# A change to a kernel

A Trainium2 kernel in raw Bass. Each change is traced through the code before it is run; then its result is given, and at the end why.

## The inputs

From the reference program:

~~~python
kernel_name = 'mk_macaron_d1_jaxref_r4_5a853a'
_drawn_inputs = setup_inputs
def setup_inputs(seed: int=0):
    np.random.seed(seed)
    _w = jnp.asarray
    def _L0_attn_setup():
        import jax, jax.numpy as jnp
        import numpy as np
        B, S, D, H = (2, 512, 256, 16)
        HD = D // H
        key = jax.random.key(seed)
        ks = jax.random.split(key, 5)
        return {'x': jax.random.normal(ks[0], (B, S, D), dtype=jnp.float32), 'qkv_w': jax.random.normal(ks[1], (3 * D, D), dtype=jnp.float32) * (1.0 / np.sqrt(D)), 'qkv_b': jax.random.normal(ks[2], (3 * D,), dtype=jnp.float32) * 0.02, 'proj_w': jax.random.normal(ks[3], (D, D), dtype=jnp.float32) * (1.0 / np.sqrt(D)), 'proj_b': jax.random.normal(ks[4], (D,), dtype=jnp.float32) * 0.02}
    _L0_attn_in = _L0_attn_setup()
    def _L0_ffn_setup():
        import jax, jax.numpy as jnp
        import numpy as np
        TOP_K = 4
        CAP_FACTOR = 4
        def swiglu(x, w1, w2, w3):
            return jax.nn.silu(x @ w1) * (x @ w3) @ w2
        key = jax.random.key(seed)
        ks = jax.random.split(key, 8)
        B, S, D, H, E = (2, 512, 256, 128, 32)
        Hs = 2 * H
        sd = lambda *sh: 1.0 / np.sqrt(sh[-2])
        x = jax.random.normal(ks[0], (B, S, D), dtype=jnp.float32)
        Wg = jax.random.normal(ks[1], (D, E), dtype=jnp.float32) * (1.0 / np.sqrt(D))
        W1 = jax.random.normal(ks[2], (E, D, H), dtype=jnp.float32) * (1.0 / np.sqrt(D))
        W3 = jax.random.normal(ks[3], (E, D, H), dtype=jnp.float32) * (1.0 / np.sqrt(D))
        W2 = jax.random.normal(ks[4], (E, H, D), dtype=jnp.float32) * (1.0 / np.sqrt(H))
        Ws1 = jax.random.normal(ks[5], (D, Hs), dtype=jnp.float32) * (1.0 / np.sqrt(D))
        Ws3 = jax.random.normal(ks[6], (D, Hs), dtype=jnp.float32) * (1.0 / np.sqrt(D))
        Ws2 = jax.random.normal(ks[7], (Hs, D), dtype=jnp.float32) * (1.0 / np.sqrt(Hs))
        return {'x': x, 'Wg': Wg, 'W1': W1, 'W2': W2, 'W3': W3, 'Ws1': Ws1, 'Ws2': Ws2, 'Ws3': Ws3}
    _L0_ffn_in = _L0_ffn_setup()
    _d = {'L0_attn_x': _L0_attn_in['x'], 'L0_attn_qkv_w': _L0_attn_in['qkv_w'], 'L0_attn_qkv_b': _L0_attn_in['qkv_b'], 'L0_attn_proj_w': _L0_attn_in['proj_w'], 'L0_attn_proj_b': _L0_attn_in['proj_b'], 'L0_ffn_Wg': _L0_ffn_in['Wg'], 'L0_ffn_W1': _L0_ffn_in['W1'], 'L0_ffn_W2': _L0_ffn_in['W2'], 'L0_ffn_W3': _L0_ffn_in['W3'], 'L0_ffn_Ws1': _L0_ffn_in['Ws1'], 'L0_ffn_Ws2': _L0_ffn_in['Ws2'], 'L0_ffn_Ws3': _L0_ffn_in['Ws3']}
    _x0 = _d['L0_attn_x']
    _d['L0_attn_x'] = jax.random.normal(jax.random.fold_in(jax.random.key(seed), 1), (1, 4096, 256), dtype=_x0.dtype)
    del _x0
    return _d
def setup_inputs(seed=0):
    import zlib
    import numpy as np
    out = dict(_drawn_inputs(seed))
    spreads = {}
    factors = {'L0_attn_proj_b': 3.162}
    for name, (base, spread) in spreads.items():
        noise = np.random.default_rng([zlib.crc32(name.encode()), seed]).standard_normal(out[name].shape)
        drawn = base * np.exp(spread * noise) if base else spread * noise
        out[name] = jnp.asarray(drawn.astype(out[name].dtype))
    for name, factor in factors.items():
        out[name] = (out[name] * factor).astype(out[name].dtype)
    return out
~~~

## The kernel

This version passes the check below. Parts that the changes do not touch are left out, as marked.

~~~python
import numpy as np
import concourse.bass as bass
from concourse import mybir
from contextlib import ExitStack
F32 = mybir.dt.float32
BF16 = mybir.dt.bfloat16
F16 = mybir.dt.float16
I32 = mybir.dt.int32
ACT = mybir.ActivationFunctionType
ALU = mybir.AluOpType
AX = mybir.AxisListType.X
P = 128
T = 4096
D = 256
DC = D // P
NT = T // P
E = 32
H = 128
HS = 256
HSC = HS // P
# ... lines 21 to 27 left out
BLK = 512
NB = T // BLK
TPB = BLK // P
NH = 16
HD = D // NH
SCALE = HD ** -0.5
NPART = 2
NSHIFT = 3
SHIFT_ROW = 2 * HD
# ... lines 37 to 39 left out
HALF_ROWS = P // 2
EARLY = 4
# ... lines 42 to 50 left out
    def sem(name):
        if name not in made:
            made[name] = nc.alloc_semaphore(f"{stage}_{name}")
        return made[name]
# ... lines 55 to 57 left out
        self.eng, self.sem, self.n, self.base = eng, sem, 0, 0
# ... lines 59 to 76 left out
def skewed(eng, count, unroll, step, beside=None):
    first = 2
# ... lines 79 to 84 left out
    rounds = (count - 2 - first) // unroll
# ... lines 86 to 92 left out
def carried(eng, seen):
    eng.sem_inc(seen, 1)
def has(j, d, count):
    return 0 <= j + d < count if isinstance(j, int) else True
def build(nc, a, out):
    ctx = ExitStack()
    with ctx:
        sem = semaphores(nc, "k", None)
        def sb(name, shape, dt, c=ctx):
            return c.enter_context(nc.sbuf_tensor(name, shape, dt))
# ... lines 103 to 108 left out
        part_d = dram("part_d", (NPART, 2 * D, T), F16)
        shift_d = dram("shift_d", (NSHIFT, NH, T), F16)
        head_d = dram("head_d", (NB, D, BLK), F32)
# ... lines 112 to 114 left out
        X = RA[:, :].rearrange("p (t d) -> p t d", t=NT)
        XNT = RB[:, :].rearrange("p (b c q) -> p b c q", b=NB, c=DC)
        spare = WE[:, :, :].rearrange("p e w -> p (e w)")
        V = spare[:, 0:NT * D].rearrange("p (t d) -> p t d", t=NT)
        ops = spare[:, NT * D:2 * NT * D].bitcast(F16).rearrange("p (n t) -> p n t", n=4)
        hd_early = ops[:, 0:2, :].rearrange("p n t -> p (n t)").bitcast(F32).rearrange("p (b c q) -> p b c q", b=EARLY, c=DC)
        hd_in = [sem(f"hd{b}") for b in range(NB)]
# ... lines 122 to 151 left out
    sb, pb = env["sb"], env["pb"]
# ... lines 153 to 155 left out
        sem = semaphores(nc, f"f{L}", keep)
        pair_slot = sb(f"pair_slot{L}", [P, NT, TOPK], I32, keep)
        pair_weight = sb(f"pair_weight{L}", [P, NW, TOPK], F32, keep)
        room = sb(f"ws{L}", [P, 2 * DC * HS + HSC * D], F32, keep)
# ... lines 160 to 176 left out
def route(nc, a, L, sem, sb, pb, X, XNT, WE, env, ident, xn_d, slot_token, tile_expert, pair_slot,
          A2, TW, slot8, room):
    U = 4
    GROUPS = ((0, 8), (8, 8), (16, 8), (24, 4), (28, 4))
    CENTRE, SCALED, LATER, EVICT, LOGITS = 6, 7, 9, 10, 11
    SOFTMAX = {start + count + LOGITS: n for n, (start, count) in enumerate(GROUPS)}
    SLOTS = NT + LOGITS + 5
    hd, hd_early, hd_in, pwt, head_d = XNT, env["hd_early"], env["hd_in"], env["pwt"], env["head_d"]
    with ExitStack() as c:
# ... lines 186 to 244 left out
        with nc.Block() as block:
# ... lines 246 to 264 left out
            def _(pool):
                own = Chain(pool, sem("pool"))
# ... lines 267 to 290 left out
                        pool.wait_ge(sem("turned"), t - U + 1)
# ... lines 292 to 318 left out
                        act.wait_ge(sem("turned"), t + 1)
# ... lines 320 to 325 left out
                            act.wait_ge(sem("turned"), t - U + 1)
# ... lines 327 to 336 left out
                        act.activation(SC[:, group(n), :], SC[:, group(n), :], ACT.Exp).then_inc(sem("exped"), 1)
# ... lines 338 to 371 left out
                    last.then_inc(sem("turned"), 1)
# ... lines 373 to 417 left out
            def _(v):
                own = Chain(v, sem("dve"))
# ... lines 420 to 425 left out
                        v.wait_ge(env["sem"](f"x_in{t // TPB}"), 16)
# ... lines 427 to 436 left out
                def inverse(b):
# ... lines 438 to 440 left out
                def chosen(n, at):
                    start, count = GROUPS[n]
                    w = group(n)
                    if at == 0:
                        scores = by_tile(psL[n % 2][:, 0:count * E])
# ... lines 446 to 449 left out
                        v.wait_ge(sem("exped"), n + 1)
# ... lines 451 to 531 left out
def experts(nc, a, L, sem, sb, pb, WE, ident, xn_d, pair_d, slot_token, tile_expert,
            slot_key, slot_weight, slot8, pair_weight, ws1, ws3, ws2, env):
    U = 4
    gathered = [env["sem"](f"gathered{u}") for u in range(U)]
    with ExitStack() as c:
        LAPS = 4
        index = sb(f"index{L}", [P, LAPS, U], I32, c)
# ... lines 539 to 547 left out
        psO = [pb(f"psO{i}_{L}", [P, D], F32, c) for i in range(2)]
        with nc.Block() as block:
# ... lines 550 to 604 left out
            def _(v):
                def weigh(i, u):
                    one = [P, TOPK, E]
                    key, weight = (ap[:, bass.ds(i, 1), :].to_broadcast(one) for ap in (slot_key, slot_weight))
                    if u == 0:
                        v.tensor_tensor(match[:, 0, :, :], key,
                                        slot8[:, bass.ds(i, 1), 0:TOPK].rearrange("p a k -> p (a k)").unsqueeze(2).to_broadcast(one),
                                        ALU.is_equal).then_inc(sem("matched"), 1)
                    elif u == 1:
                        v.wait_ge(sem("matched"), i + 1)
                        v.scalar_tensor_tensor(match[:, 1, :, :], match[:, 0, :, :], 0.5, weight, ALU.mult, ALU.mult).then_inc(sem("weighted"), 1)
                    elif u == 2:
                        v.wait_ge(sem("weighted"), i + 1)
                        v.tensor_reduce(pair_weight[:, bass.ds(i, 1), :].rearrange("p a k -> p (a k)"), match[:, 1, :, :], AX, ALU.add)\
                         .then_inc(sem("summed"), 1)
                    else:
                        v.wait_ge(sem("summed"), i + 1)
# ... lines 622 to 630 left out
                def turned(j):
# ... lines 632 to 651 left out
            def _(act):
                for u in range(U):
                    act.sem_inc(sem(f"stored{u}"), 16)
                def step(j, s, lap):
                    if has(j, 1, NJ):
                        act.wait_ge(sem("up"), j + 2)
                        if has(j, -1, NJ):
                            act.wait_ge(sem("hid_ready"), j)
                        act.activation(gate[:, (s + 1) % 2, :], psH[(s + 1) % 2][:, 0:P], ACT.Silu).then_inc(sem("gated"), 1)
                    if has(j, -1, NJ):
                        act.wait_ge(sem("down"), j)
                        act.wait_ge(sem(f"stored{(s - 1) % U}"), lap(-1) * 16 + 16)
                        act.activation(ob[:, (s - 1) % U, :], psO[(s - 1) % 2][:, :], ACT.Copy).then_inc(sem("ob_ready"), 1)
# ... lines 665 to 677 left out
def combine(nc, a, L, sem, sb, pb, X, XNT, pair_d, pair_slot, pair_weight, ws1, ws3, ws2, env):
# ... lines 679 to 682 left out
    y_in = [env["sem"](f"rows_in{s}") for s in range(AHEAD)]
    with ExitStack() as c:
# ... lines 685 to 690 left out
        def row(s):
# ... lines 692 to 709 left out
                    carried(pool, sem("seen_pool"))
# ... lines 711 to 786 left out
def attention(nc, a, env):
    sem, sb, pb = env["heads_sem"], env["sb"], env["pb"]
    X, V, ops, spare, ident = env["X"], env["V"], env["ops"], env["spare"], env["ident"]
    part_d, shift_d, head_d = env["part_d"], env["shift_d"], env["head_d"]
    Q, K = [ops[:, 2 * r, :] for r in range(2)], [ops[:, 2 * r + 1, :] for r in range(2)]
# ... lines 792 to 810 left out
def combine_project(nc, a, f_sem, sb, pb, X, XNT, pair_d, pair_slot, pair_weight, ws1, ws3, ws2, ident, env):
    AHEAD = 4
    YS = AHEAD * TOPK
    NE = 2 * D // P
    NQ, NW = 3 * D // P, 4 * D // P
    ORDER = (6, 7, 4, 5, 0, 1, 2, 3)
    QB = 3
    LAG = TPB + 3
    SLOTS = NT + LAG + 1
    y_in = [env["sem"](f"y_in{s}") for s in range(YS)]
    sem = env["heads_sem"]
    V, ops, spare, norms = env["V"], env["ops"], env["spare"], env["norms"]
    Q, K = [ops[:, 2 * r, :] for r in range(2)], [ops[:, 2 * r + 1, :] for r in range(2)]
# ... lines 824 to 828 left out
    part_d, shift_d = env["part_d"], env["shift_d"]
# ... lines 830 to 836 left out
    with ExitStack() as c:
# ... lines 838 to 849 left out
        square = sb("square", [P, NE, BLK], BF16, c)
# ... lines 851 to 873 left out
        with nc.Block() as block:
            @block.sync
            def _(sp):
# ... lines 877 to 884 left out
                for r in range(2):
                    for n in range(2):
                        at = n * HALF_ROWS + SHIFT_ROW
# ... lines 888 to 928 left out
                    carried(pool, f_sem("seen_pool"))
# ... lines 930 to 938 left out
            def _(pe):
# ... lines 940 to 967 left out
                    last.then_inc(sem("turned"), 1)
# ... lines 969 to 977 left out
                def bank(b, i):
# ... lines 979 to 1016 left out
                for s in range(SLOTS):
                    now, past = projecting(s), projecting(s - TPB)
# ... lines 1019 to 1039 left out
            def _(act):
# ... lines 1041 to 1045 left out
                def turned(b, pair):
                    act.wait_ge(sem("turned"), 2 * b + pair + 1)
# ... lines 1048 to 1075 left out
                for s in range(SLOTS):
                    now, past = projecting(s), projecting(s - TPB)
# ... lines 1078 to 1101 left out
                def shifted(half):
# ... lines 1103 to 1106 left out
                    for h in range(2):
                        at = h * HALF_ROWS + SHIFT_ROW + 1
# ... lines 1109 to 1118 left out
            def _(v):
                own = Chain(v, sem("dve"))
# ... lines 1121 to 1148 left out
                            v.wait_ge(sem("turned"), 2 * (b - 1) + u // 2 + 1)
# ... lines 1150 to 1168 left out
                balance_weights(v, own.link, raw, bias, square_sum, span, expo_i, expo_f, power, sem("w_scaled"))
                v.wait_ge(sem("vbias"), 16)
                v.tensor_copy(vwide, vbias[:, :].unsqueeze(2).to_broadcast([P, DC, P])).then_inc(sem("vwide"), 1)
# ... lines 1172 to 1175 left out
                v.tensor_tensor(out_bias[:, :], psV[:, :], out_bias[:, :], ALU.add).then_inc(sem("out_bias"), 1)
                for s in range(SLOTS):
                    now, past = projecting(s), projecting(s - TPB)
# ... lines 1179 to 1184 left out
                    if s < NT and s % TPB == TPB - 1:
                        w = slice(s - TPB + 1, s + 1)
                        v.wait_ge(sem("aggregated"), s + 1)
                        v.tensor_scalar(var[:, w], mv[:, w, 1], EPS, None, ALU.add).then_inc(sem("var"), 1)
                    if s % TPB == 0 and 1 <= s // TPB <= NB:
                        normalised(s // TPB - 1)
                    if past is not None and past[1] == 0:
                        longest(past[0])
                    if now is not None:
                        split(*now)
                own.link(v.tensor_reduce(far[:, :], key_norm[:, :], AX, ALU.max))
                v.tensor_scalar(far[:, :], far[:, :], 1.1 / 4, None, ALU.mult).then_inc(sem("far"), 1)
                own.link(v.tensor_reduce(mean_f[:, :], key_sum[:, :, :], AX, ALU.add))
                own.link(v.tensor_scalar(mean_f[:, :], mean_f[:, :], 1.0 / T, None, ALU.mult))
                v.tensor_tensor(mean_sq[:, :], mean_f[:, :], mean_f[:, :], ALU.mult).then_inc(sem("mean_sq"), 1)
                v.wait_ge(sem("mean_in"), 1)
                own.mark(v.tensor_reduce(long[:, :], query_norm[:, :], AX, ALU.max))
                own.link(v.tensor_copy(key_mean[:, :], psV[0:NH, 0:1]))
                v.tensor_scalar(low[:, :], long[:, :], key_mean[:, :], 1.1, ALU.mult, ALU.mult).then_inc(sem("far"), 1)
                v.wait_ge(sem("bounded"), 2)
                v.tensor_tensor(worst[:, :], most[:, :], below[:, :], ALU.add).then_inc(sem("worst"), 1)
                v.wait_ge(sem("worst_row"), 1)
                own.link(v.tensor_reduce(worst1[:, :], psV[0:1, 0:NH], AX, ALU.max))
                own.link(v.tensor_scalar(safe[:, :], worst1[:, :], LIMIT, None, ALU.is_le))
def head_parts(sp, dst, base, part_d, first, order, signal, tokens=slice(0, T)):
    for row, part in zip((0, HD, LAST_ROW), order):
        sp.dma_start(dst[base + row:base + row + HD, tokens], part_d[part, bass.ds(first, HD), tokens]).then_inc(signal, 16)
def load_parts(sp, Qr, Kr, part_d, pair, signal, tokens=slice(0, T)):
    for n in range(2):
        h = pair * 2 + n
        head_parts(sp, Qr, n * HALF_ROWS, part_d, h * HD, (0, 1, 0), signal, tokens)
        head_parts(sp, Kr, n * HALF_ROWS, part_d, h * HD + D, (0, 0, 1), signal, tokens)
def load_shift(sp, Qr, shift_d, pair, signal):
    for n in range(2):
        at = n * HALF_ROWS + SHIFT_ROW
        sp.dma_start(Qr[at:at + NSHIFT, :], shift_d[:, bass.ds(pair * 2 + n, 1), :].rearrange("a h t -> (a h) t"))\
          .then_inc(signal, 16)
def exact_shift(nc, sem, sb, pb, ident, safe, part_d, shift_d, first_q):
    HALF = T // 2
    with ExitStack() as c:
        ops = sb("exact_ops", [P, 2, T], F16, c)
# ... lines 1226 to 1230 left out
        psS = [pb(f"psSx{i}", [P, HALF], F32, c) for i in range(2)]
        with nc.Block() as block:
            @block.sync
            def _(sp):
                ok = sp.value_load(safe[0:1, 0:1], min_val=0, max_val=1)
                with sp.If(ok < 1):
                    with sp.Fori(0, NH) as h:
                        sp.wait_ge(sem("x_free"), h + 1)
                        carried(sp, sem("x_seen_sp"))
                        head_parts(sp, ops[:, 0, :], 0, part_d, h * HD, (0, 1, 0), sem("x_ops"))
                        head_parts(sp, ops[:, 1, :], 0, part_d, h * HD + D, (0, 0, 1), sem("x_ops"))
                        sp.wait_ge(sem("x_split"), h + 1)
                        carried(sp, sem("x_seen_sp"))
                        sp.dma_start(shift_d[:, bass.ds(h, 1), :].rearrange("a h (t p) -> (h t) a p", p=P), parts[:, :, :])\
                          .then_inc(sem("x_shift"), 16)
                        sp.wait_ge(sem("x_shift"), h * 16 + 16)
                        carried(sp, sem("x_seen_sp"))
                    load_shift(sp, first_q, shift_d, 0, sem("x_first"))
                    sp.wait_ge(sem("x_first"), 32)
            @block.tensor
            def _(pe):
                ok = pe.value_load(safe[0:1, 0:1], min_val=0, max_val=1)
                with pe.If(ok < 1):
                    pe.wait_ge(sem("x_blank"), 2)
                    pe.sem_inc(sem("x_free"), 1)
                    with pe.Fori(0, NH) as h:
                        pe.wait_ge(sem("x_ops"), h * (16 * 6) + 16 * 6)
                        carried(pe, sem("x_seen_pe"))
                        with pe.Fori(0, NT) as t:
                            for n in range(2):
                                pe.wait_ge(sem("x_read"), (h * NT + t) * 2 + (n + 1))
                                carried(pe, sem("x_seen_pe"))
                                for b in range(HALF // BLK):
                                    last = pe.matmul(psS[n][:, b * BLK:(b + 1) * BLK], ops[0:ROWS, 0, bass.ds(t * P, P)],
                                                     ops[0:ROWS, 1, n * HALF + b * BLK:n * HALF + (b + 1) * BLK],
# ... lines 1266 to 1268 left out
                        pe.transpose(psS[0][0:NT, 0:P], most[:, :], ident[:, :]).then_inc(sem("x_turned"), 1)
                        pe.sem_inc(sem("x_free"), 1)
            @block.vector
            def _(v):
                ok = v.value_load(safe[0:1, 0:1], min_val=0, max_val=1)
                with v.If(ok < 1):
                    for n in range(2):
                        v.memset(ops[SHIFT_ROW:LAST_ROW, n, :], 0.0).then_inc(sem("x_blank"), 1)
                    v.sem_inc(sem("x_read"), 2)
                    with v.Fori(0, NH) as h:
                        with v.Fori(0, NT) as t:
                            for n in range(2):
                                k = (h * NT + t) * 2 + n
                                v.wait_ge(sem("x_scores"), k + 1)
                                v.tensor_reduce(half[:, bass.ds(t, 1), n], psS[n][:, :], AX, ALU.max).then_inc(sem("x_read"), 1)
# ... lines 1284 to 1286 left out
                        v.tensor_copy(high[:, :], psS[0][0:NT, 0:P]).then_inc(sem("x_copied"), 1)
                        v.wait_ge(sem("x_copied"), h * 4 + 1)
                        v.tensor_scalar(parts[:, 0, :], high[:, :], 1.0 / STEP0, None, ALU.mult).then_inc(sem("x_copied"), 1)
                        v.wait_ge(sem("x_copied"), h * 4 + 2)
                        v.scalar_tensor_tensor(rest[:, :], parts[:, 0, :], -STEP0, high[:, :], ALU.mult, ALU.add)\
                         .then_inc(sem("x_copied"), 1)
                        v.wait_ge(sem("x_copied"), h * 4 + 3)
                        v.tensor_copy(parts[:, 1, :], rest[:, :]).then_inc(sem("x_copied"), 1)
                        v.wait_ge(sem("x_copied"), h * 4 + 4)
                        v.tensor_tensor(parts[:, 2, :], rest[:, :], parts[:, 1, :], ALU.subtract).then_inc(sem("x_split"), 1)
                        v.wait_ge(sem("x_shift"), h * 16 + 16)
def attend(nc, sem, sb, pb, Q, K, V, X, RB, series_room, room, out_bias, part_d, shift_d,
# ... lines 1299 to 1612 stand in the diff
def kernel(**inputs):
    import concourse.bacc as bacc
    from concourse.bass_utils import run_bass_kernel_spmd
    nc = bacc.Bacc("TRN2", target_bir_lowering=False, num_devices=1)
    arrays, aps = {}, {}
    for short, name in NAMES.items():
        v = np.ascontiguousarray(inputs[name])
        arrays[f"in_{short}"] = v
        aps[short] = nc.dram_tensor(f"in_{short}", v.shape, mybir.dt.from_np(v.dtype), kind="ExternalInput").ap()
    out = nc.dram_tensor("out_x", (1, T, D), F32, kind="ExternalOutput").ap()
    build(nc, aps, out)
    return run_bass_kernel_spmd(nc, [arrays], core_ids=[0]).results[0]["out_x"]
~~~

## The check

Each version is built for the chip and then run in the instruction-level simulator with its race detector on. The run must end, and the outputs must be finite and agree with the reference within bounds. A version can fail by a data race, a semaphore race, a deadlock, NaN or inf, wrong values, a read of memory that it has not written, or a refusal by the build. The simulator fills memory that was never written with NaN and refuses most reads of bytes that still belong to an earlier tile.

## Change 1, to the kernel above

~~~diff
--- before.py
+++ after.py
@@ -1299,314 +1299,281 @@
            head_d, hd_early, hd_in):
     KT = NT
     QG = 4
-    BOTH = 2 * QG
     PAIRS = NH // 2
+    GROUPS = PAIRS * QG
     HALF = 2 * BLK
-    SPLIT, WHOLE = 29, (30, 31)
-    SPLIT_AT = 32
-    KEPT = tuple((kt, h) for kt in range(SPLIT_AT // 2) for h in range(2)) + ((SPLIT, 0),) \
-        + tuple((kt, h) for kt in range(SPLIT_AT // 2, SPLIT) for h in range(2))
-    SERIES = ((SPLIT, 1),) + tuple((kt, h) for kt in WHOLE for h in range(2))
-    CHUNKS, DCHUNKS, SETS = len(KEPT), len(SERIES), 4
-    DUNITS = 2 * DCHUNKS
-    BODY = BOTH * CHUNKS
+    KEPT = KT - 3
+    CHUNKS = 2 * KEPT
+    DUETS, DUNITS = 3, 6
+    READS = 2 * DUNITS
+    UNITS = GROUPS * CHUNKS
     HELD = 3
     RING = 8
     LAG = 2
-    START = 5
-    DIVERT_AT = (10, 12, 14, 16, 19, 22, 26, 30, 34, 42)
-    WEIGH_AT = {kt: KEPT.index((kt, 1)) + LAG for kt in range(SPLIT)}
-    WEIGH_AT.update({SPLIT: 37, 30: 52, 31: CHUNKS + 4})
-    LATE = tuple(kt for kt in sorted(WEIGH_AT, key=WEIGH_AT.get) if WEIGH_AT[kt] >= CHUNKS)
-    ORDER = tuple(sorted(WEIGH_AT, key=lambda kt: WEIGH_AT[kt] % CHUNKS))
-    SCALED = KT - DCHUNKS // 2
-    CREDIT = KT
     LOADS = 14
     LOG2E = 1.4426950408889634
     LOWEST = -127.0 * 2 ** 23
     MANTISSA, EXPONENT, ONE, FLIP = 0x007FFFFF, 0x7F800000, 0x3F800000, 0x40000000
-    LEAD = 0.0009387883043495351
-    TERMS = (265.3877942593623, 188.4105889553094, 57.43304343677408, 20.582234962657083, -0.21226445643765277)
-    def hold(m):
-        return 1 if m % BODY == BODY - 1 else m % BODY % HELD
-    def held_before(m):
-        return [p for p in range(m - 2 * HELD, m) if hold(p) == hold(m)][-1]
-    def at(g, kt, h):
-        return g * CHUNKS + KEPT.index((kt, h))
+    LEAD = 3.430155814350824e-05
+    TERMS = (7317.71252, 1325.56323, 38.7851540, 3.73876140)
+    FIRST_DIVERTS = (0, 2, 4, 6)
+    DIVERTS = (5, 8, 11, 14, 17, 21, 25, 29, 34, 38, 42, 46)
+    LATER_DIVERTS = (8, 11, 13, 16, 19, 22, 26, 30, 34, 38, 42, 46)
+    def order(g):
+        at = (12, 21, 30) if g == 0 else (7, 18, 29)
+        kts = list(range(KEPT))
+        for n, x in zip(at, range(DUETS)):
+            kts.insert(n, KEPT + x)
+        return kts
+    def weigh_slot(g, n):
+        kt = order(g)[n]
+        slot = (33 * KT + 10 * n * CHUNKS) // (10 * KT)
+        return max(slot, 2 * kt + LAG) if kt < KEPT else slot
     def weighed(g, kt):
-        return (g + (kt in LATE)) * KT + ORDER.index(kt) + 1 + CREDIT
+        return g * KT + order(g).index(kt) + 1
+    def diverts(g):
+        now = [(slot, g, d) for d, slot in enumerate(FIRST_DIVERTS)] if g == 0 else []
+        slots = LATER_DIVERTS if g == 0 else DIVERTS
+        for k, slot in enumerate(slots):
+            if k + 4 < READS:
+                now.append((slot, g, k + 4))
+            elif g + 1 < GROUPS:
+                now.append((slot, g + 1, k + 4 - READS))
+        return now
     with ExitStack() as c:
-        values = sb("values", [P, 2, 2, KT + 1, 2 * HD], F32, c)
+        values = sb("values", [P, 2, 2, KT, 2 * HD], F32, c)
         sums = sb("sums", [P, BLK], F32, c)
         turned = sb("turned_sums", [P, BLK], F32, c)
         inverse = sb("inverse", [P, BLK // 32], F32, c)
-        scaled = [sb(f"scaled{k}", [P, HALF], I32, c)[:, :] for k in range(SETS)]
+        scaled = [sb(f"scaled{k}", [P, HALF], I32, c)[:, :] for k in range(4)]
         series = [sb(f"series{k}", [P, HALF], F32, c)[:, :] for k in range(2)] \
             + [series_room[:, k * HALF:(k + 1) * HALF] for k in range(2)]
-        fraction = [room[:, k * HALF:(k + 1) * HALF] for k in range(SETS)]
+        square = [room[:, k * HALF:(k + 1) * HALF] for k in range(2)]
         probs = [RB[:, n * HALF:(n + 1) * HALF] for n in range(RING)]
         psS = [pb(f"psS{i}", [P, HALF], F32, c) for i in range(HELD)]
         psO = [pb(f"psO_{i}", [P, BLK], F32, c) for i in range(2)]
-        def rounds(eng, body):
-            with eng.Fori(0, PAIRS // 2 - 1) as r:
-                body(r, False)
-            body(PAIRS // 2 - 1, True)
         with nc.Block() as block:
             @block.gpsimd
             def _(pool):
                 for r in range(2):
                     for n in range(2):
-                        pool.memset(values[:, r, n, 0:SCALED, 0:HD], 1.0).then_inc(sem("value_ones"), 1)
-                        pool.memset(values[:, r, n, SCALED:, 0:HD], LEAD).then_inc(sem("value_ones"), 1)
+                        pool.memset(values[:, r, n, 0:KEPT, 0:HD], 1.0).then_inc(sem("value_ones"), 1)
+                        pool.memset(values[:, r, n, KEPT:, 0:HD], LEAD).then_inc(sem("value_ones"), 1)
                 for b in range(NB):
                     pool.tensor_tensor(X[:, b * TPB:(b + 1) * TPB, :], X[:, b * TPB:(b + 1) * TPB, :],
                                        out_bias[:, :].unsqueeze(1).to_broadcast([P, TPB, D]), ALU.add).then_inc(sem("biased"), 1)
                 pool.wait_ge(sem("biased"), NB)
-                def body(r2, last):
-                    for g in range(BOTH):
-                        if g % QG == QG - 1 and not last:
-                            r = g // QG
-                            pool.wait_ge(sem("pv"), r2 * (BOTH * KT) + weighed(g, WHOLE[1]))
-                            carried(pool, sem("seen_pool"))
-                            for n in range(2):
-                                head = bass.ds((r2 * 4 + (2 * r + 4 + n)) * HD, HD)
-                                pool.tensor_copy(values[:, r, n, 0:SCALED, HD:], V[:, 0:SCALED, head]).then_inc(sem("filled"), 1)
-                                pool.tensor_copy(values[:, r, n, SCALED:, HD:], V[:, SPLIT:, head]).then_inc(sem("copied"), 1)
-                            pool.wait_ge(sem("copied"), r2 * 4 + (2 * r + 2))
-                            carried(pool, sem("seen_pool"))
-                            for n in range(2):
-                                pool.tensor_scalar(values[:, r, n, SCALED:, HD:], values[:, r, n, SCALED:, HD:], LEAD, None, ALU.mult)\
-                                    .then_inc(sem("filled"), 1)
-                rounds(pool, body)
+                for pair in range(2, PAIRS):
+                    pool.wait_ge(sem("pv"), (pair - 1) * QG * KT)
+                    for n in range(2):
+                        head = slice((pair * 2 + n) * HD, (pair * 2 + n + 1) * HD)
+                        pool.tensor_copy(values[:, pair % 2, n, 0:KEPT, HD:], V[:, 0:KEPT, head]).then_inc(sem("filled"), 1)
+                        pool.tensor_scalar(values[:, pair % 2, n, KEPT:, HD:], V[:, KEPT:, head], LEAD, None, ALU.mult)\
+                            .then_inc(sem("filled"), 1)
             @block.sync
             def _(sp):
-                for r in range(2):
-                    if r == 0:
-                        sp.sem_inc(sem("ops0"), 16 * LOADS)
-                    else:
-                        load_parts(sp, Q[r], K[r], part_d, r, sem(f"ops{r}"))
-                        load_shift(sp, Q[r], shift_d, r, sem(f"ops{r}"))
-                def body(r2, last):
-                    for r in range(2):
-                        for q in range(QG):
-                            g = r2 * (2 * QG) + (r * QG + q)
-                            if last and r == 1 and q == 1:
-                                sp.wait_ge(sem("scored"), r2 * BODY + BODY // 2)
-                            if last and r == 1 and 1 <= q <= EARLY // 2:
-                                sp.wait_ge(sem("o_stored"), 16 * 4 * (g + 1))
-                                for b in (2 * q - 2, 2 * q - 1):
-                                    sp.dma_start(hd_early[:, b, :, :], head_d[b, :, :].rearrange("(c p) q -> p c q", p=P))\
-                                      .then_inc(hd_in[b], 16)
-                            sp.wait_ge(sem("weighted"), g + 1)
-                            carried(sp, sem("seen_sp"))
-                            for j in range(4):
-                                sp.dma_start(head_d[2 * q + j // 2, bass.ds((r2 * 4 + (2 * r + j % 2)) * HD, HD), :],
-                                             sums[32 * j + HD:32 * j + 2 * HD, :]).then_inc(sem("o_stored"), 16)
-                        if not last:
-                            sp.wait_ge(sem("scored"), r2 * BODY + BODY // 2 * (r + 1))
-                            carried(sp, sem("seen_sp"))
-                            load_parts(sp, Q[r], K[r], part_d, r2 * 2 + (2 + r), sem(f"ops{r}"))
-                            load_shift(sp, Q[r], shift_d, r2 * 2 + (2 + r), sem(f"ops{r}"))
-                rounds(sp, body)
-                sp.wait_ge(sem("o_stored"), 16 * 4 * (PAIRS * QG + 1))
+                sp.sem_inc(sem("ops0"), 16 * LOADS)
+                load_parts(sp, Q[1], K[1], part_d, 1, sem("ops1"))
+                load_shift(sp, Q[1], shift_d, 1, sem("ops1"))
+                for pair in range(PAIRS):
+                    r = pair % 2
+                    for q in range(QG):
+                        g = pair * QG + q
+                        if pair == PAIRS - 1 and 1 <= q <= EARLY // 2:
+                            if q == 1:
+                                sp.wait_ge(sem("scored"), (PAIRS - 1) * QG * CHUNKS)
+                            sp.wait_ge(sem("o_stored"), 16 * 4 * g)
+                            for b in (2 * q - 2, 2 * q - 1):
+                                sp.dma_start(hd_early[:, b, :, :], head_d[b, :, :].rearrange("(c p) q -> p c q", p=P))\
+                                  .then_inc(hd_in[b], 16)
+                        sp.wait_ge(sem("weighted"), g + 1)
+                        for j in range(4):
+                            sp.dma_start(head_d[2 * q + j // 2, (pair * 2 + j % 2) * HD:(pair * 2 + j % 2 + 1) * HD, :],
+                                         sums[32 * j + HD:32 * j + 2 * HD, :]).then_inc(sem("o_stored"), 16)
+                    if pair + 2 < PAIRS:
+                        sp.wait_ge(sem("scored"), (pair + 1) * QG * CHUNKS)
+                        load_parts(sp, Q[r], K[r], part_d, pair + 2, sem(f"ops{r}"))
+                        load_shift(sp, Q[r], shift_d, pair + 2, sem(f"ops{r}"))
+                sp.wait_ge(sem("o_stored"), 16 * 4 * GROUPS)
             @block.tensor
             def _(pe):
-                pe.sem_inc(sem("pv"), CREDIT)
+                def operands(g):
+                    pair = g // QG
+                    pe.wait_ge(sem(f"ops{pair % 2}"), (pair // 2 + 1) * (16 * LOADS))
                 def score(ps, g, kt, j):
                     r, q = g // QG % 2, g % QG
                     rows = slice(j % 2 * HALF_ROWS, j % 2 * HALF_ROWS + ROWS)
                     first = (2 * q + j // 2) * BLK
                     return pe.matmul(ps, K[r][rows, kt * P:(kt + 1) * P], Q[r][rows, first:first + BLK], start=True, stop=True)
-                def scores(r2, m):
-                    g, i = m // CHUNKS, m % CHUNKS
-                    kt, h = KEPT[i]
-                    if i == 0 and g % QG == 0:
-                        pe.wait_ge(sem(f"ops{g // QG % 2}"), (r2 + g // BOTH) * (16 * LOADS) + 16 * LOADS)
+                def scores(m):
+                    g, i = divmod(m, CHUNKS)
+                    kt, h = divmod(i, 2)
+                    if i == 0 and g == 0:
+                        operands(g)
                     if m >= HELD:
-                        pe.wait_ge(sem("exped"), r2 * BODY + (held_before(m) + 1))
+                        pe.wait_ge(sem("exped"), m - HELD + 1)
                     for n in range(2):
-                        last = score(psS[hold(m)][:, n * BLK:(n + 1) * BLK], g, kt, 2 * h + n)
+                        last = score(psS[m % HELD][:, n * BLK:(n + 1) * BLK], g, kt, 2 * h + n)
                     last.then_inc(sem("scored"), 1)
-                def divert(r2, g, d):
-                    kt, h = SERIES[d // 2]
-                    if d == 0:
-                        pe.wait_ge(sem("o_out"), r2 * BOTH + (g + 1))
+                def divert(g, d):
+                    unit, n = divmod(d, 2)
+                    if d == 0 and g % QG == 0 and g > 0:
+                        operands(g)
+                    if d == 4 and g > 0:
+                        pe.wait_ge(sem("o_out"), g)
+                    if g * READS + d > 0:
+                        pe.wait_ge(sem("d_read"), g * READS + d)
+                    bank = psO[1] if g == 0 else psO[g % 2] if d < 4 else psO[(g + 1) % 2]
+                    score(bank[:, :], g, KEPT + unit // 2, 2 * (unit % 2) + n).then_inc(sem("d_scored"), 1)
+                def weigh(g, kt):
+                    pair = g // QG
+                    r = pair % 2
+                    if kt == 0:
+                        if g > 0:
+                            pe.wait_ge(sem("d_read"), g * READS + 4)
+                        if g % QG == 0:
+                            pe.wait_ge(sem("filled"), 4 * pair + 4)
+                    if kt < KEPT:
+                        pe.wait_ge(sem("exped"), g * CHUNKS + 2 * kt + 2)
                     else:
-                        pe.wait_ge(sem("d_read"), r2 * (BOTH * DUNITS) + (g * DUNITS + d + 1))
-                    score(psO[(g + 1) % 2][:, :], g, kt, 2 * h + d % 2).then_inc(sem("d_scored"), 1)
-                def weigh(r2, g, kt):
-                    r = g // QG % 2
-                    if kt == 0:
-                        pe.wait_ge(sem("d_read"), r2 * (BOTH * DUNITS) + (g * DUNITS + 1))
-                        if g % QG == 0:
-                            pe.wait_ge(sem("filled"), (r2 + g // BOTH) * 8 + (4 * r + 4))
-                    for h in (1, 0):
-                        if (kt, h) in KEPT:
-                            pe.wait_ge(sem("exped"), r2 * BODY + (at(g, kt, h) + 1))
-                            break
-                    for h in (1, 0):
-                        if (kt, h) in SERIES:
-                            pe.wait_ge(sem("d_exped"), r2 * (BOTH * DCHUNKS) + (g * DCHUNKS + SERIES.index((kt, h)) + 1))
-                            break
+                        pe.wait_ge(sem("d_exped"), g * DUNITS + 2 * (kt - KEPT) + 2)
                     for j in range(4):
                         h, w = j // 2, slice(j % 2 * BLK, (j % 2 + 1) * BLK)
-                        if (kt, h) in KEPT:
-                            row, weights = kt, probs[at(g, kt, h) % RING][:, w]
+                        if kt < KEPT:
+                            weights = probs[(g * CHUNKS + 2 * kt + h) % RING][:, w]
                         else:
-                            row = SCALED + kt - SPLIT
-                            weights = series[(g * DCHUNKS + SERIES.index((kt, h))) % SETS][:, w]
-                        last = pe.matmul(psO[g % 2][32 * j:32 * (j + 1), :], values[:, r, j % 2, row, :], weights,
-                                         start=(kt == 0), stop=(kt == WHOLE[1]))
+                            weights = series[(g * DUETS + kt - KEPT) % 2 * 2 + h][:, w]
+                        last = pe.matmul(psO[g % 2][32 * j:32 * (j + 1), :], values[:, r, j % 2, kt, :], weights,
+                                         start=(kt == 0), stop=(kt == order(g)[-1]))
                     last.then_inc(sem("pv"), 1)
-                def slot(r2, m, last):
-                    g, i = m // CHUNKS, m % CHUNKS
-                    if m + LAG < BODY or not last:
-                        scores(r2, m + LAG)
-                    if i in DIVERT_AT:
-                        divert(r2, g, DIVERT_AT.index(i))
-                    for kt in ORDER:
-                        if WEIGH_AT[kt] % CHUNKS == i:
-                            if kt not in LATE:
-                                weigh(r2, g, kt)
-                            elif g >= 1:
-                                weigh(r2, g - 1, kt)
-                            else:
-                                pe.sem_inc(sem("pv"), 1)
-                def body(r2, last):
-                    for m in range(START, BODY + (0 if last else START)):
-                        slot(r2, m, last)
-                    if last:
-                        for kt in LATE:
-                            weigh(r2, BOTH - 1, kt)
                 for m in range(LAG):
-                    scores(0, m)
+                    scores(m)
                 pe.wait_ge(sem("value_ones"), 8)
-                for m in range(START):
-                    slot(0, m, False)
-                rounds(pe, body)
+                for g in range(GROUPS):
+                    at = diverts(g)
+                    own = [(weigh_slot(g, n), kt) for n, kt in enumerate(order(g))]
+                    before = [(weigh_slot(g - 1, n) - CHUNKS, kt) for n, kt in enumerate(order(g - 1))] if g else []
+                    for i in range(CHUNKS):
+                        m = g * CHUNKS + i
+                        if m + LAG < UNITS:
+                            scores(m + LAG)
+                        for slot, dg, d in at:
+                            if slot == i:
+                                divert(dg, d)
+                        for slot, kt in before:
+                            if slot == i:
+                                weigh(g - 1, kt)
+                        for slot, kt in own:
+                            if slot == i:
+                                weigh(g, kt)
+                for slot, kt in own:
+                    if slot >= CHUNKS:
+                        weigh(GROUPS - 1, kt)
             @block.scalar
             def _(act):
-                def body(r2, last):
-                    for m in range(BODY):
-                        act.wait_ge(sem("scored"), r2 * BODY + (m + 1))
-                        g, (kt, h) = (m - RING) // CHUNKS, KEPT[(m - RING) % CHUNKS]
-                        if h == 0:
-                            act.wait_ge(sem("pv"), r2 * (BOTH * KT) + weighed(g, kt))
-                        act.activation(probs[m % RING], psS[hold(m)][:, :], ACT.Exp, scale=SCALE).then_inc(sem("exped"), 1)
-                rounds(act, body)
+                for m in range(UNITS):
+                    act.wait_ge(sem("scored"), m + 1)
+                    if m >= RING and m % 2 == 0:
+                        g, i = divmod(m - RING, CHUNKS)
+                        act.wait_ge(sem("pv"), weighed(g, i // 2))
+                    act.activation(probs[m % RING], psS[m % HELD][:, :], ACT.Exp, scale=SCALE).then_inc(sem("exped"), 1)
             @block.vector
             def _(v):
-                def fill(r):
+                def fill(pair):
                     for n in range(2):
-                        head = slice((r * 2 + n) * HD, (r * 2 + n + 1) * HD)
-                        v.tensor_copy(values[:, r, n, 0:SCALED, HD:], V[:, 0:SCALED, head]).then_inc(sem("filled"), 1)
-                        v.tensor_scalar(values[:, r, n, SCALED:, HD:], V[:, SPLIT:, head], LEAD, None, ALU.mult)\
+                        head = slice((pair * 2 + n) * HD, (pair * 2 + n + 1) * HD)
+                        v.tensor_copy(values[:, pair, n, 0:KEPT, HD:], V[:, 0:KEPT, head]).then_inc(sem("filled"), 1)
+                        v.tensor_scalar(values[:, pair, n, KEPT:, HD:], V[:, KEPT:, head], LEAD, None, ALU.mult)\
                          .then_inc(sem("filled"), 1)
-                def buffers(g, x):
-                    k = (g * DCHUNKS + x) % SETS
-                    return scaled[k], fraction[k], series[k]
-                def read(r2, g, d):
-                    v.wait_ge(sem("d_scored"), r2 * (BOTH * DUNITS) + (g * DUNITS + d + 1))
-                    v.tensor_scalar(buffers(g, d // 2)[0][:, d % 2 * BLK:(d % 2 + 1) * BLK], psO[(g + 1) % 2][:, :],
+                def at(g, u):
+                    return (g * DUETS + u // 2) % 2 * 2 + u % 2
+                def read(g, d):
+                    u, n = divmod(d, 2)
+                    bank = psO[1] if g == 0 else psO[g % 2] if d < 4 else psO[(g + 1) % 2]
+                    v.wait_ge(sem("d_scored"), g * READS + d + 1)
+                    before = g * DUNITS + u - 3
+                    if n == 0 and before > 0:
+                        v.wait_ge(sem("d_exped"), before)
+                    v.tensor_scalar(scaled[at(g, u)][:, n * BLK:(n + 1) * BLK], bank[:, :],
                                     SCALE * LOG2E * 2 ** 23, LOWEST, ALU.mult, ALU.max).then_inc(sem("d_read"), 1)
-                def bits(r2, g, x):
-                    scaled_x, fraction_x, series_x = buffers(g, x)
-                    v.wait_ge(sem("d_read"), r2 * (BOTH * DUNITS) + (g * DUNITS + 2 * x + 3))
-                    v.tensor_scalar(fraction_x.bitcast(I32), scaled_x, MANTISSA, ONE, ALU.bitwise_and, ALU.bitwise_or)\
-                     .then_inc(sem(f"poly{x}"), 1)
-                def powers(r2, g, x):
-                    scaled_x, fraction_x, series_x = buffers(g, x)
-                    v.tensor_scalar(scaled_x, scaled_x, EXPONENT, FLIP, ALU.bitwise_and, ALU.bitwise_xor)\
-                     .then_inc(sem(f"poly{x}"), 1)
-                def after(r2, g, x, n):
-                    v.wait_ge(sem(f"poly{x}"), r2 * (BOTH * 6) + (g * 6 + n))
-                def first(r2, g, x):
-                    scaled_x, fraction_x, series_x = buffers(g, x)
-                    after(r2, g, x, 1)
-                    if x == SETS:
-                        v.wait_ge(sem("pv"), r2 * (BOTH * KT) + weighed(g, SPLIT))
-                    v.scalar_tensor_tensor(series_x, fraction_x, TERMS[4], fraction_x, ALU.add, ALU.mult).then_inc(sem(f"poly{x}"), 1)
-                def middle(r2, g, n, x):
-                    scaled_x, fraction_x, series_x = buffers(g, x)
-                    after(r2, g, x, n + 2)
-                    v.scalar_tensor_tensor(series_x, series_x, TERMS[4 - n], fraction_x, ALU.add, ALU.mult).then_inc(sem(f"poly{x}"), 1)
-                def ending(r2, g, x):
-                    scaled_x, fraction_x, series_x = buffers(g, x)
-                    after(r2, g, x, 6)
-                    v.scalar_tensor_tensor(series_x, series_x, TERMS[0], scaled_x.bitcast(F32), ALU.add, ALU.mult)\
-                     .then_inc(sem("d_exped"), 1)
-                def exponentials(r2, g):
-                    bits(r2, g, 0)
-                    read(r2, g, 2)
-                    powers(r2, g, 0)
-                    read(r2, g, 3)
-                    first(r2, g, 0)
-                    bits(r2, g, 1)
-                    powers(r2, g, 1)
-                    read(r2, g, 4)
-                    first(r2, g, 1)
-                    middle(r2, g, 1, 0)
-                    read(r2, g, 5)
-                    middle(r2, g, 1, 1)
-                    middle(r2, g, 2, 0)
-                    middle(r2, g, 2, 1)
-                    read(r2, g, 6)
-                    middle(r2, g, 3, 0)
-                    middle(r2, g, 3, 1)
-                    ending(r2, g, 0)
-                    ending(r2, g, 1)
-                    read(r2, g, 7)
-                    for x in (2, 3):
-                        bits(r2, g, x)
-                        powers(r2, g, x)
-                    for x in (2, 3):
-                        first(r2, g, x)
-                    read(r2, g, 8)
-                    middle(r2, g, 1, 2)
-                    middle(r2, g, 1, 3)
-                    middle(r2, g, 2, 2)
-                    read(r2, g, 9)
-                    middle(r2, g, 2, 3)
-                    middle(r2, g, 3, 2)
-                    middle(r2, g, 3, 3)
-                    ending(r2, g, 2)
-                    ending(r2, g, 3)
-                    bits(r2, g, 4)
-                    powers(r2, g, 4)
-                    first(r2, g, 4)
-                    for n in (1, 2, 3):
-                        middle(r2, g, n, 4)
-                    ending(r2, g, 4)
+                def bits(g, u):
+                    k = at(g, u)
+                    v.wait_ge(sem("d_read"), g * READS + 2 * u + 2)
+                    n = g * DUETS + u // 2
+                    if n >= 2:
+                        v.wait_ge(sem("pv"), weighed((n - 2) // DUETS, KEPT + (n - 2) % DUETS))
+                    v.tensor_scalar(series[k].bitcast(I32), scaled[k], MANTISSA, ONE, ALU.bitwise_and, ALU.bitwise_or)\
+                     .then_inc(sem(f"poly{u}"), 1)
+                    v.tensor_scalar(scaled[k], scaled[k], EXPONENT, FLIP, ALU.bitwise_and, ALU.bitwise_xor)\
+                     .then_inc(sem(f"poly{u}"), 1)
+                def squares(g, u):
+                    v.wait_ge(sem(f"poly{u}"), 5 * g + 1)
+                    v.scalar_tensor_tensor(square[u % 2], series[at(g, u)], TERMS[3], series[at(g, u)], ALU.add, ALU.mult)\
+                     .then_inc(sem(f"poly{u}"), 1)
+                def fourths(g, u):
+                    v.wait_ge(sem(f"poly{u}"), 5 * g + 3)
+                    v.scalar_tensor_tensor(series[at(g, u)], square[u % 2], TERMS[2], square[u % 2], ALU.add, ALU.mult)\
+                     .then_inc(sem(f"poly{u}"), 1)
+                def sixths(g, u):
+                    v.wait_ge(sem(f"poly{u}"), 5 * g + 4)
+                    v.scalar_tensor_tensor(series[at(g, u)], series[at(g, u)], TERMS[1], square[u % 2], ALU.add, ALU.mult)\
+                     .then_inc(sem(f"poly{u}"), 1)
+                def ending(g, u):
+                    v.wait_ge(sem(f"poly{u}"), 5 * g + 5)
+                    v.scalar_tensor_tensor(series[at(g, u)], series[at(g, u)], TERMS[0], scaled[at(g, u)].bitcast(F32),
+                                           ALU.add, ALU.mult).then_inc(sem("d_exped"), 1)
                 by_query = turned[:, :].rearrange("p (b j) -> p b j", j=2 * HD)
-                v.sem_inc(sem("o_stored"), 16 * 4)
-                v.sem_inc(sem("o_out"), 1)
-                v.sem_inc(sem("d_read"), 1)
-                for r in range(2):
-                    fill(r)
-                for d in range(2):
-                    read(0, 0, d)
-                def body(r2, last):
-                    for g in range(BOTH):
-                        now = r2 * BOTH + g
-                        more = not last or g + 1 < BOTH
-                        exponentials(r2, g)
-                        v.wait_ge(sem("pv"), r2 * (BOTH * KT) + (weighed(g, WHOLE[1]) if more else BOTH * KT + len(LATE) + CREDIT))
-                        carried(v, sem("seen_v"))
-                        v.transpose(turned[:, :], psO[g % 2][:, :]).then_inc(sem("o_out"), 1)
-                        v.wait_ge(sem("o_out"), now + 2)
-                        v.reciprocal(inverse[:, :], by_query[:, :, 0]).then_inc(sem("inverted"), 1)
-                        if more:
-                            read(r2, g + 1, 0)
-                        v.wait_ge(sem("inverted"), now + 1)
-                        v.tensor_tensor(by_query[:, :, HD:], by_query[:, :, HD:],
-                                        inverse[:, :].unsqueeze(2).to_broadcast([P, BLK // 32, HD]), ALU.mult).then_inc(sem("divided"), 1)
-                        if more:
-                            read(r2, g + 1, 1)
-                        v.wait_ge(sem("o_stored"), now * (16 * 4) + 16 * 4)
-                        carried(v, sem("seen_v"))
-                        v.wait_ge(sem("divided"), now + 1)
-                        v.transpose(sums[:, :], turned[:, :]).then_inc(sem("weighted"), 1)
-                rounds(v, body)
+                def normalise(g):
+                    v.wait_ge(sem("pv"), (g + 1) * KT)
+                    v.transpose(turned[:, :], psO[g % 2][:, :]).then_inc(sem("o_out"), 1)
+                    v.wait_ge(sem("o_out"), g + 1)
+                    v.reciprocal(inverse[:, :], by_query[:, :, 0]).then_inc(sem("inverted"), 1)
+                    v.wait_ge(sem("inverted"), g + 1)
+                    v.tensor_tensor(by_query[:, :, HD:], by_query[:, :, HD:],
+                                    inverse[:, :].unsqueeze(2).to_broadcast([P, BLK // 32, HD]), ALU.mult).then_inc(sem("divided"), 1)
+                    if g >= 1:
+                        v.wait_ge(sem("o_stored"), 16 * 4 * g)
+                    v.wait_ge(sem("divided"), g + 1)
+                    v.transpose(sums[:, :], turned[:, :]).then_inc(sem("weighted"), 1)
+                def opening(g):
+                    for u in range(2):
+                        bits(g, u)
+                    for u in range(2):
+                        squares(g, u)
+                    for u in range(2):
+                        fourths(g, u)
+                def duet(g, u, after):
+                    for step in (squares, fourths, sixths, ending):
+                        if after is not None:
+                            read(*after.pop(0))
+                        step(g, u)
+                        step(g, u + 1)
+                for pair in range(2):
+                    fill(pair)
+                for d in range(4):
+                    read(0, d)
+                opening(0)
+                for g in range(GROUPS):
+                    if g:
+                        normalise(g - 1)
+                    read(g, 4)
+                    for u in range(2):
+                        sixths(g, u)
+                    read(g, 5)
+                    for u in range(2):
+                        ending(g, u)
+                    read(g, 6)
+                    bits(g, 2)
+                    read(g, 7)
+                    bits(g, 3)
+                    duet(g, 2, [(g, d) for d in range(8, READS)])
+                    for u in (4, 5):
+                        bits(g, u)
+                    more = g + 1 < GROUPS
+                    duet(g, 4, [(g + 1, d) for d in range(4)] if more else None)
+                    if more:
+                        opening(g + 1)
+                normalise(GROUPS - 1)
 NAMES = {"x": "L0_attn_x", "qkv_w": "L0_attn_qkv_w", "qkv_b": "L0_attn_qkv_b", "proj_w": "L0_attn_proj_w",
          "proj_b": "L0_attn_proj_b", "Wg": "L0_ffn_Wg", "W1": "L0_ffn_W1", "W2": "L0_ffn_W2", "W3": "L0_ffn_W3",
          "Ws1": "L0_ffn_Ws1", "Ws2": "L0_ffn_Ws2", "Ws3": "L0_ffn_Ws3"}
~~~

### Trace

1. Hunks, in order.
- Constants: KEPT = 29, CHUNKS = 58, GROUPS = 32, UNITS = 1856, DUNITS = 6, READS = 12. The polynomial is new.
- `order`, `weigh_slot`, `diverts` are new; `weighed` keeps its name and returns a new count.
- Buffers: `values` loses a row, `square` (2 × HALF in `room`) replaces four `fraction`. `series`, `scaled`, `probs`, `psS`, `psO` keep their sizes.
- Pool: static pairs 2..7, semaphores `filled`, `pv`.
- SP: unrolled; the `o_stored` credit is gone.
- PE: unrolled; the `pv` credit is gone; diverts use both psO banks.
- ACT: unrolled, `pv` waits on even m.
- DVE: new polynomial steps, `poly0..5`, credits on `d_read`, `o_out`, `o_stored` gone.

2. Polynomial. `squares` gives y = f² + 3.7387614f, then `fourths`, `sixths`, `ending` give (y³ + T2y² + T1y + T0)·2^e.
- At f = 1: y = 4.73876, sum 106.4 + 871.0 + 6281.5 + 7317.7 = 14576.6, times LEAD = 0.50000.
- At f = 1.5: y = 7.85814, sum 20614.4, product 0.70711.
- At f = 2: sum 29153.2, product 1.00000.

So it is 2^(f−2). For t = 0, FLIP turns exponent bits 0 into 2.0, giving 1; for t = −1, 0x7F800000 xor 0x40000000 is 1.0, giving 0.5. Right. The sum before LEAD is about 27 times the old one, which costs under five bits of fp32 exponent. The bound `LIMIT` on scores is not printed.

3. Row scaling. Rows 0..28 get ones and V; rows 29..31 get LEAD and V·LEAD, in `fill` and in the pool alike. `weigh` uses row `kt` directly, and series weights exist exactly for kt 29..31. Numerator and denominator agree.

4. Order and slots. `order(0)` puts 29, 30, 31 at positions 12, 21, 30; later groups at 7, 18, 29. `weigh_slot` is floor(3.3 + 1.8125n), raised to 2kt + 2 for kept tiles. Position 0 gives slot 3; 30 gives 57; 31 (kt 28) gives 59, that is slot 1 of the next group. Slots never decrease (g = 0: 24, 25, 26 around n = 12; g ≥ 1: 14, 15, 17 around n = 7), so issue order matches `weighed`, and `stop` falls on kt 28. After the last group, only slot 59 remains and the final loop issues it.

5. Can ACT and PE lock? `exp` m (even, m ≥ 8) waits for tile kt of unit m − 8, so m = 2kt + 8. `scores(m + 3)`, issued at slot m + 1, is the first to need that exp. The weigh must sit at slot ≤ 2kt + 8: kt 0 at 3 ≤ 8, kt 12 of group 0 at 26 ≤ 32, kt 17 later at 37 ≤ 42, kt 28 at 59 ≤ 64. No lock. One even wait covers the odd unit too, since `weigh` consumes both halves and 58 is even, keeping parity across groups.

6. psO banks. Group g accumulates in psO[g % 2].
- Group 0: all diverts use psO[1].
- Group g, d 0..3: psO[g % 2], issued in g − 1 at slots 34, 38, 42, 46. Was that bank's former sum, group g − 2, read out? Divert 4 of g − 1 waited `o_out >= g - 1`, earlier on PE.
- d ≥ 4: psO[(g + 1) % 2], after `pe.wait_ge(sem("o_out"), g)`.

`weigh(g, 0)` waits `g * READS + 4`, so the four reads are finished before accumulation starts. Every divert waits for all earlier reads. The Trainium skill's PSUM page says start clears the bank × written quadrants; each of the four j goes to its own quadrant, and no divert enters an open bank, since the tail of g − 1 is issued at slot 1 and divert 4 at slot 5 or later.

7. Does the `o_out` wait hang PE? `normalise(g - 1)` needs `pv` = 32g, reached by the slot-1 weigh, before slot 5. DVE reaches it after `opening(g)`, whose `bits` need kt 30 of g − 1 (slot 35 or 41). That holds.

8. Rest of the DVE–PE cycle.
- kt 29 at slot 15 needs `d_exped` 6g + 2: endings follow reads 4 and 5, diverted at slots 5 and 8. Group 0: 8 and 11 against 25.
- kt 30 at slot 35 needs the first duet, whose last read is d 11 at slot 29; group 0: 30 against 41.
- kt 31 at slot 55 needs reads of (g + 1, 0..3), last at 46; group 0: 57.
- `bits(g, 4)` waits for kt 29 of the same group, whose units ended earlier.

Last group: no further diverts, `after` is None, and `normalise(31)` waits 1024, the full count.

9. Reuse of `scaled` and `series`. `at` equals (6g + u) mod 4. `read` waits `d_exped >= 6g + u - 3`, meaning unit U − 4 ended: for (0, 8), u = 4 gives 1, met by ending(0, 0). `bits` waits for the weigh of duet n − 2, the previous PE reader: n = 2 gives kt 29 of group 0. `weigh` waits `6g + 2x + 2` and indexes the same buffer. These close.

10. Same-engine hazards on DVE. The `poly` counts are 1, 2 (bits), 3 (squares), 4 (fourths), 5 (sixths); each reader waits for its producer's count, so read-after-write has a semaphore, as the VectorE page of the Trainium skill requires. The in-place second op of `bits` overwrites what the first read: that page says the next op does not begin until the pipe empties, and both operands start at partition 0. `square[u % 2]` is rewritten only after `sixths` of its former unit.

11. Loads. `load_parts` plus `load_shift` make 14 DMAs, hence 224. Pair 2 waits for 448 on `ops0`, made of the 224 credit and one load. Reloading waits for all scores of the old pair, issued at slot 55 or so, after its last divert at slot 29; matmuls complete in order per the TensorE page. `operands` for a new pair is met at slot 34 by divert 0, before `scores` begins it at slot 56. Pair 2 is loaded once `weighted` reaches 4, in group 4; it is needed in group 7.

12. Values and stores. Pool pair 2 waits `pv` 128, all of pair 0; `weigh(8, 0)` waits `filled` 12. `normalise(g)` waits `o_stored` 64g before rewriting `sums`; the credit's removal matches everywhere printed. `hd_early` overlays Q[0], K[0]; SP waits 7·232 scored and 64g stored first, with pair 7 using Q[1], K[1].

13. Legality and space. psS takes 6 banks and psO 2, eight in all. `square` lies in the old `fraction` room, and SBUF shrinks. One new semaphore, `poly5`, against removed ones. GpSimd touches only SBUF.

14. Weighing. No count or bank disagreed. The riskiest new access is a divert into the psO bank that last held a sum; `pe.wait_ge(sem("o_out"), g)` and the `d_read` wait in `weigh` close it. The remaining doubt is the unprinted dtypes of `room` and `series_room` and the score bound. The forecast is a pass.

Verdict before the run: it passes the check (chance of passing: 88 in 100).

### Result

The version passed the check. It also gave the right result on a Trainium2 chip.

## Why change 1 passed

A near version failed with a data race:

~~~text
RaceCondition: Single-core race (core 0)
WRITE(scaled2) without proper synchronization with prior op READ(scaled2) which is DVE instruction #1432, but this WRITE is only synchronized with DVE instructions through #1431.
Prior Instruction I-28288 : DVE TensorScalarPtr wait:S[a_poly2]>=5 out=[dt.float32@WE_set+16384:[[24576, 128], [1, 1024]]] in=[dt.float32@WE_set+16384:[[24576, 128], [1, 1024]], 7317.71252, dt.float32@scaled2_set:[[1024, 128], [1, 1024]]] op0=AluOpType.add reverse0=False op1=AluOpType.mult reverse1=False apply_transpose=False is_tensor_scalar_addr=False is_scalar_tensor_tensor=True is_tensor_tensor_scan=False negate_second_output=False  update:S[a_d_exped]++1
[cut]
~~~

From that version to this one:

~~~diff
--- before.py
+++ after.py
@@ -1492,4 +1492,7 @@
                     bank = psO[1] if g == 0 else psO[g % 2] if d < 4 else psO[(g + 1) % 2]
                     v.wait_ge(sem("d_scored"), g * READS + d + 1)
+                    before = g * DUNITS + u - 3
+                    if n == 0 and before > 0:
+                        v.wait_ge(sem("d_exped"), before)
                     v.tensor_scalar(scaled[at(g, u)][:, n * BLK:(n + 1) * BLK], bank[:, :],
                                     SCALE * LOG2E * 2 ** 23, LOWEST, ALU.mult, ALU.max).then_inc(sem("d_read"), 1)
~~~

The tightest place is the reuse of `scaled`: four buffers serve a rolling stream of units, and the next group's reads are woven into the current duet. Unit (1, 0) has `at` = (3 + 0) % 2 * 2 + 0 = 2, the buffer of unit (0, 2). What keeps it right is `if n == 0 and before > 0: v.wait_ge(sem("d_exped"), before)`: for `read(1, 0)`, `before` is 6 + 0 - 3 = 3, the third increment, that of `ending(0, 2)`. That ending is earlier on the same engine, so the wait cannot hang.

The near version lacks these lines. Its message names the prior read: TERMS[0] 7317.71252, `a_poly2` >= 5, input `scaled2`, which is `ending(0, 2)`. The writer is not named; likely `read(1, 0)`. Without the new wait its latest link is `d_scored` 13, from the divert that waited `d_read` 12, that is `read(0, 11)`, the instruction issued just before `ending(0, 2)`. This fits "only synchronized with DVE instructions through #1431" against #1432. The `pv` wait in `bits(0, 4)` proves only `d_exped` 2.

The rule comes from the message: a write on the same engine can still need a synchronised link to the earlier read. The near version on a chip: not run.

The trace in hindsight. The forecast was right. Step 9 decided it: it quoted `d_exped >= 6g + u - 3` as "unit U − 4 ended", which is exactly the near version's missing link. Step 14 named the psO diverts as riskiest instead.

Step 10 is false where it says "the next op does not begin until the pipe empties": the VectorE page adds that a next op that is not held starts earlier, and the second op of `bits` has the same start partition in each memory. Why the detector accepts that in-place pair is not printed.

The passes settle, for these inputs, the doubts over the dtypes of `room` and `series_room` and the score bound; both rested on left-out lines.

To carry over. When reads of the next unit are interleaved into a ring of scratch buffers, find for each overwrite the last reader of that buffer and a semaphore count that proves that very instruction complete, even when both run on the Vector engine; a link proving the instruction just before it is one short.
